# A change to a kernel

A Trainium2 kernel in raw Bass. Each change is traced through the code before it is run; then its result is given, and at the end why.

## The inputs

From the reference program:

~~~python
kernel_name = 'mk_adj_preln_d2_adj_r2_b61508'
_drawn_inputs = setup_inputs
def setup_inputs(seed: int=0):
    np.random.seed(seed)
    _w = jnp.asarray
    def _rec_inputs():
        import jax
        import jax.numpy as jnp
        _gk = jax.random.key(seed)
        x = -0.0003929 + 0.9999 * jax.random.normal(jax.random.fold_in(_gk, 1), (32, 256, 256), jnp.float32)
        _a = jax.random.bernoulli(jax.random.fold_in(_gk, 2), 0.0078125, (32, 256, 256))
        _a = jnp.logical_or(_a, jnp.eye(256, dtype=bool))
        _af = _a.astype(jnp.float32)
        _af = _af * jax.random.uniform(jax.random.fold_in(_gk, 3), (32, 256, 256), jnp.float32, 0.05, 1)
        adj = _af
        return (x, adj)
    x, adj = _rec_inputs()
    def _L0_gnn_setup():
        import jax, jax.numpy as jnp
        import numpy as np
        EPS = 1e-06
        key = jax.random.key(seed)
        k1, k2, k3 = jax.random.split(key, 3)
        B, N, F, O = (8, 2048, 256, 256)
        x = jax.random.normal(k1, (B, N, F), dtype=jnp.float32)
        adj = jax.random.uniform(k2, (B, N, N), dtype=jnp.float32)
        W = jax.random.normal(k3, (O, 2 * F), dtype=jnp.float32) * (1.0 / np.sqrt(2 * F))
        return {'x': x, 'adj': adj, 'W': W}
    _L0_gnn_all = _L0_gnn_setup()
    _L0_gnn_in = {k: v for k, v in _L0_gnn_all.items() if k in ('W',)}
    del _L0_gnn_all
    def _L1_gnn_setup():
        import jax, jax.numpy as jnp
        import numpy as np
        EMBED_DIM = 256
        NUM_HEADS = 8
        HEAD_DIM = EMBED_DIM // NUM_HEADS
        SCALE = HEAD_DIM ** (-0.5)
        B, S = (16, 512)
        key = jax.random.key(seed)
        ks = jax.random.split(key, 12)
        init = lambda k, shape: jax.random.normal(k, shape, dtype=jnp.float32) * EMBED_DIM ** (-0.5)
        return {'x': jax.random.normal(ks[0], (B, S, EMBED_DIM), dtype=jnp.float32), 'adj_matrix': jax.random.uniform(ks[1], (B, S, S), dtype=jnp.float32), 'bond_matrix': jax.random.uniform(ks[2], (B, S, S), dtype=jnp.float32), 'Wq': init(ks[3], (EMBED_DIM, EMBED_DIM)), 'bq': jnp.zeros((EMBED_DIM,), jnp.float32), 'Wk': init(ks[4], (EMBED_DIM, EMBED_DIM)), 'bk': jnp.zeros((EMBED_DIM,), jnp.float32), 'Wv': init(ks[5], (EMBED_DIM, EMBED_DIM)), 'bv': jnp.zeros((EMBED_DIM,), jnp.float32), 'Wo': init(ks[6], (EMBED_DIM, EMBED_DIM)), 'bo': jnp.zeros((EMBED_DIM,), jnp.float32), 'seq_len': S}
    _L1_gnn_all = _L1_gnn_setup()
    _L1_gnn_in = {k: v for k, v in _L1_gnn_all.items() if k in ('Wq', 'bq', 'Wk', 'bk', 'Wv', 'bv', 'Wo', 'bo')}
    del _L1_gnn_all
    return {'x': x, 'adj': adj, 'L0_gnn_W': _L0_gnn_in['W'], 'L1_gnn_Wq': _L1_gnn_in['Wq'], 'L1_gnn_bq': _L1_gnn_in['bq'], 'L1_gnn_Wk': _L1_gnn_in['Wk'], 'L1_gnn_bk': _L1_gnn_in['bk'], 'L1_gnn_Wv': _L1_gnn_in['Wv'], 'L1_gnn_bv': _L1_gnn_in['bv'], 'L1_gnn_Wo': _L1_gnn_in['Wo'], 'L1_gnn_bo': _L1_gnn_in['bo']}
def setup_inputs(seed=0):
    import zlib
    import numpy as np
    out = dict(_drawn_inputs(seed))
    spreads = {'L1_gnn_bq': (0.0, 0.8),
     'L1_gnn_bk': (0.0, 0.8),
     'L1_gnn_bv': (0.0, 0.1),
     'L1_gnn_bo': (0.0, 0.1)}
    factors = {'L1_gnn_Wq': 8.0, 'L1_gnn_Wk': 8.0}
    for name, (base, spread) in spreads.items():
        noise = np.random.default_rng([zlib.crc32(name.encode()), seed]).standard_normal(out[name].shape)
        drawn = base * np.exp(spread * noise) if base else spread * noise
        out[name] = jnp.asarray(drawn.astype(out[name].dtype))
    for name, factor in factors.items():
        out[name] = (out[name] * factor).astype(out[name].dtype)
    return out
~~~

## The kernel

This version passes the check below. Parts that the changes do not touch are left out, as marked.

~~~python
from contextlib import ExitStack
import concourse.bass as bass
from concourse import mybir
ALU = mybir.AluOpType
ACT = mybir.ActivationFunctionType
F32 = mybir.dt.float32
F32R = mybir.dt.float32r
P = 128
N = 256
F = 256
T = N // P
H = 8
D = F // H
G = P // D
LN_EPS = 1e-5
DEG_EPS = 1e-6
SCALE2 = 2.0 * float(D) ** -0.5
LOWEST = -3.0e38
PARTS = ((0, 0), (0, 1), (1, 0))
K_LO, K_HI, Q_HI, Q_LO = range(4)
STACK = ((K_HI, Q_HI), (K_LO, Q_HI), (K_HI, Q_LO))
STACK_ROWS = D * len(STACK)
STACK_INC = 16 * len(STACK)
AHEAD, BEHIND = 4, 3
FIRST_PAIR = 2
def shifted(i, by):
    return (i[0], i[1] + by)
def wait_count(eng, sem, i, per=1, more=0):
    j, c = i
    fixed = per * c + more
    if isinstance(j, int):
        if fixed > 0:
            eng.wait_ge(sem, fixed)
    else:
        assert 2 * per * FIRST_PAIR + fixed > 0
        eng.wait_ge(sem, j * (2 * per) + fixed)
def wait_dma(eng, sems, i, inc=16):
    j, c = i
    sem, fixed = sems[c % 2], inc * (c // 2 + 1)
    if isinstance(j, int):
        if fixed > 0:
            eng.wait_ge(sem, fixed)
    else:
        assert inc * FIRST_PAIR + fixed > 0
        eng.wait_ge(sem, j * inc + fixed)
def pass_waits(eng, s_passed):
    eng.sem_inc(s_passed, 1)
def batch_of(dram, i):
    return dram[i[0] * 2 + i[1]]
def build(nc, x, adjq, adjt, w0, wq, wk, wv, wo, bq, bk, bv, bo, out):
    B = x.shape[0]
    assert B % 2 == 0 and B >= 16 and N == 2 * P and F == 2 * P
    with ExitStack() as ctx:
        def sb(name, shape, dt=F32):
            return ctx.enter_context(nc.sbuf_tensor(name, shape, dt))
        def ps(name):
            return ctx.enter_context(nc.psum_tensor(name, [P, T, 256], F32))
        def sem(name):
            return ctx.enter_context(nc.semaphore(name))
        def sems(name):
            return [sem(f"{name}_of_parity{p}") for p in range(2)]
        w_raw = sb("w_raw", [P, 12, 256])
        w_hi, w_lo = sb("w_hi", [P, 12, 256], F32R), sb("w_lo", [P, 12, 256], F32R)
        W = (w_hi, w_lo)
        W0, WQ, WK, WV, WO = 0, 4, 6, 8, 10
        bq_sb, bk_sb, bv_sb = (sb(n, [P, T]) for n in ("bq_sb", "bk_sb", "bv_sb"))
        bv_wide = sb("bv_wide", [P, T, P])
# ... lines 68 to 73 left out
        adjt_sb = [sb(f"adjt_sb{p}", [P, T, N]) for p in range(2)]
# ... lines 75 to 78 left out
        var1, var2 = sb("var1", [P, T]), sb("var2", [P, T])
        rstd1, rstd2 = sb("rstd1", [P, T]), sb("rstd2", [P, T])
        y1, y2 = sb("y1", [P, T, F]), sb("y2", [P, T, F])
        at = (sb("at_hi", [P, T, N], F32R), sb("at_lo", [P, T, N], F32R))
        h1t = (sb("h1t_hi", [P, T, N], F32R), sb("h1t_lo", [P, T, N], F32R))
        nbr_in = (sb("nbr_in_hi", [P, T, F], F32R), sb("nbr_in_lo", [P, T, F], F32R))
        deg, deg_max, deg_inv = sb("deg", [P, T]), sb("deg_max", [P, T]), sb("deg_inv", [P, T])
        self_part = sb("self_part", [P, T, F])
        l0_sum = sb("l0_sum", [P, T, F])
        x1 = [sb(f"x1_{p}", [P, T, F]) for p in range(2)]
        x1_biased = [sb(f"x1_biased{p}", [P, T, F]) for p in range(2)]
        h2t = (sb("h2t_hi", [P, T, N], F32R), sb("h2t_lo", [P, T, N], F32R))
        kq = [sb(f"kq{p}", [P, 4, T, N], F32R) for p in range(2)]
        kq_stack = [sb(f"kq_stack{p}", [STACK_ROWS, G, 2, T, N], F32R) for p in range(2)]
        v_sb = [sb(f"v_sb{p}", [P, T, F]) for p in range(2)]
# ... lines 94 to 96 left out
        probs = [sb(f"probs{p}", [P, T, N]) for p in range(2)]
        attn = [sb(f"attn{p}", [P, T, N]) for p in range(2)]
        attn_t = sb("attn_t", [P, H, T, N])
        ctxt = (sb("ctxt_hi", [P, T, N], F32R), sb("ctxt_lo", [P, T, N], F32R))
        out_sb = [sb(f"out_sb{p}", [P, T, F]) for p in range(2)]
        ps_s = [ps("ps_s0"), ps("ps_s1")]
        ps_t = [ps("ps_t0"), ps("ps_t1")]
        ps_ctx = ps("ps_ctx")
        ps_front = [ps(f"ps_front{r}") for r in range(3)]
        s_weights_first, s_weights = sem("s_weights_first"), sem("s_weights")
        s_x, s_adjt, s_adjq, s_mask = sems("s_x"), sems("s_adjt"), sems("s_adjq"), sems("s_mask")
        s_stored = sems("s_stored")
# ... lines 109 to 112 left out
        s_w_hi, s_w_lo = sem("s_w_hi"), sem("s_w_lo")
# ... lines 114 to 123 left out
        s_ctx_hi, s_ctx_lo = sem("s_ctx_hi"), sem("s_ctx_lo")
        s_out, s_added = sem("s_out"), sem("s_added")
        s_stats1, s_mv1, s_var1 = sem("s_stats1"), sem("s_mv1"), sem("s_var1")
        s_rstd1, s_y1 = sem("s_rstd1"), sem("s_y1")
        s_at_hi, s_at_lo = sem("s_at_hi"), sem("s_at_lo")
        s_y1t, s_h1t_hi, s_h1t_lo = sem("s_y1t"), sem("s_h1t_hi"), sem("s_h1t_lo")
        s_nbr_in, s_nbr_in_hi, s_nbr_in_lo = sem("s_nbr_in"), sem("s_nbr_in_hi"), sem("s_nbr_in_lo")
        s_self, s_self_copied = sem("s_self"), sem("s_self_copied")
        s_nbr = sem("s_nbr")
        s_deg, s_deg_max, s_deg_inv = sem("s_deg"), sem("s_deg_max"), sem("s_deg_inv")
        s_l0_sum, s_x1 = sem("s_l0_sum"), sem("s_x1")
# ... lines 135 to 137 left out
        s_y2t, s_h2t_hi, s_h2t_lo = sem("s_y2t"), sem("s_h2t_hi"), sem("s_h2t_lo")
        s_q, s_q_hi, s_q_lo = sem("s_q"), sem("s_q_hi"), sem("s_q_lo")
        s_k, s_k_hi, s_k_lo = sem("s_k"), sem("s_k_hi"), sem("s_k_lo")
        s_v, s_v_copied = sem("s_v"), sem("s_v_copied")
        block = ctx.enter_context(nc.Block())
        def there(i, by=0):
            return not isinstance(i[0], int) or 0 <= i[1] + by < B
        def at_start(i, c):
            return isinstance(i[0], int) and i[1] == c
        def head_there(i, g):
            return there(i, g // H)
        def run(eng, iteration):
            last_pair = (B - 2 - AHEAD) // 2
            for c in range(-AHEAD, 2 * FIRST_PAIR):
                iteration((0, c))
            with eng.Fori(FIRST_PAIR, last_pair + 1) as j:
                iteration((j, 0))
                iteration((j, 1))
            for c in range(2 * last_pair + 2, B + BEHIND):
                iteration((0, c))
        @block.sync
        def _(sp):
            def load_weights():
                for dst, src in ((w_raw[:, W0:WQ, :], w0), (bv_sb[:, :], bv)):
                    sp.dma_start(dst, src).then_inc(s_weights_first, 16)
                for dst, src in ((w_raw[:, WO:WO + T, :], wo), (bo_row[:, :], bo), (w_raw[:, WQ:WQ + T, :], wq),
                                 (w_raw[:, WK:WK + T, :], wk), (w_raw[:, WV:WV + T, :], wv),
                                 (bq_sb[:, :], bq), (bk_sb[:, :], bk)):
                    sp.dma_start(dst, src).then_inc(s_weights, 16)
            def stack(m, g):
                for r, (k_part, q_part) in enumerate(STACK):
                    sp.dma_start(kq_stack[m[1] % 2][D * r:D * r + D, g, :, :, :].bitcast(F32),
                                 kq[m[1] % 2][D * g:D * g + D, k_part:q_part + 1:q_part - k_part, :, :].bitcast(F32))\
                      .then_inc(s_stack[g][m[1] % 2], 16)
            def iteration(i):
# ... lines 173 to 192 left out
                if there(i, 3):
                    m = shifted(i, 3)
                    wait_count(sp, s_at_lo, m, 1, -1)
                    pass_waits(sp, s_passed)
                    sp.dma_start(adjt_sb[m[1] % 2][:, :, :], batch_of(adjt, m)).then_inc(s_adjt[m[1] % 2], 16)
                    if at_start(m, 0):
                        load_weights()
# ... lines 200 to 224 left out
        def _(pe):
            mm = nc.tensor.matmul
            def product(dst, stationary, moving, first_s=0, first_m=0):
                for o in range(T):
                    for c in range(T):
                        for n, (a, b) in enumerate(PARTS):
                            last = mm(dst[:, o, :], stationary[a][:, first_s + c, o * P:o * P + P],
                                      moving[b][:, first_m + c, :],
                                      start=(c == 0 and n == 0), stop=(c == T - 1 and n == len(PARTS) - 1))
                return last
            def transposed(dst, src):
                for f in range(T):
                    for t in range(T):
                        last = nc.tensor.transpose(dst[:, f, t * P:t * P + P], src[:, t, f * P:f * P + P], ident[:, :])
                return last
            def bank_read(eng, *readers):
                for s_reader, m in readers:
                    if there(m):
                        wait_count(eng, s_reader, m, 1, 1)
                        return
            def scores(i, g):
                p, ft, j = (i[1] + g // H) % 2, g % H // G, g % G
                wait_count(pe, s_masked, i, H, g - 1)
                if ft == 0:
                    wait_dma(pe, s_stack[j], shifted(i, g // H), STACK_INC)
                for t in range(T):
                    last = mm(ps_s[g % 2][:, t, :], kq_stack[p][:, j, 1, ft, t * P:t * P + P],
                              kq_stack[p][:, j, 0, ft, :],
                              start=True, stop=True)
                last.then_inc(s_scores, 1)
            def attn_transposed(i, g):
                wait_count(pe, s_attn, i, H, g + 1)
                wait_count(pe, s_attn_copied, i, H, g - 1)
                transposed(ps_t[g % 2], attn[g % 2]).then_inc(s_attn_t, 1)
            def context(i, ft):
                for c in range(T):
                    for j in range(G):
                        h = G * ft + j
                        last = mm(ps_ctx[D * j:D * j + D, ft, :], v_sb[i[1] % 2][:, c, D * h:D * h + D],
                                  attn_t[:, h, c, :], start=(c == 0), stop=(c == T - 1))
                return last
            def output_bias():
                pe.wait_ge(s_consts, 2)
                pe.wait_ge(s_weights, 16 * 7)
                pe.wait_ge(s_bv_wide, 1)
                for c in range(T):
                    mm(ps_ctx[:, 0, :], bv_wide[:, c, :], w_raw[:, WO + c, :], start=(c == 0), stop=False)
                mm(ps_ctx[:, 0, :], ones_row[:, :], bo_row[:, :], start=False, stop=True)\
                  .then_inc(s_bias_ready, 1)
            pe.wait_ge(s_ident, 2)
            def iteration(i):
                for g in range(H):
                    if head_there(i, g + 1):
                        scores(i, g + 1)
                    if g == 0 and there(i, -2):
                        m = shifted(i, -2)
                        wait_count(pe, s_ctx_lo, m, 1, 1)
                        bank_read(pe, (s_self_copied, shifted(m, 4)),
                                      (s_v_copied, shifted(m, 2)),
                                      (s_added, shifted(m, -1)))
                        product(ps_front[0], ctxt, W, first_m=WO).then_inc(s_out, 1)
                    if g == 1 and there(i, 3):
                        m = shifted(i, 3)
                        wait_count(pe, s_y1, m, 1, 1)
                        bank_read(pe, (s_k_lo, shifted(m, -2)),
                                      (s_h2t_lo, shifted(m, -2)),
                                      (s_h1t_lo, shifted(m, -1)))
                        transposed(ps_front[2], y1).then_inc(s_y1t, 1)
                    if g == 4 and there(i, -1):
                        m = shifted(i, -1)
                        wait_count(pe, s_attn_copied, m, H, H)
                        context(m, 1).then_inc(s_ctx, 1)
                    if g == 5 and there(i, 3):
                        m = shifted(i, 3)
                        if at_start(m, 0):
                            pe.wait_ge(s_w_lo, 1)
                        wait_count(pe, s_h1t_lo, m, 1, 1)
                        bank_read(pe, (s_v_copied, shifted(m, -2)),
                                      (s_added, shifted(m, -5)),
                                      (s_self_copied, shifted(m, -1)))
                        product(ps_front[0], h1t, W, first_m=W0).then_inc(s_self, 1)
                    if g == 7 and there(i, 2):
                        m = shifted(i, 2)
                        if at_start(m, 0):
                            pe.wait_ge(s_w_hi, 2)
                            pe.wait_ge(s_w_lo, 2)
                        wait_count(pe, s_h2t_lo, m, 1, 1)
                        bank_read(pe, (s_nbr_in_lo, shifted(m, 1)), (s_l0_sum, m), (s_q_lo, shifted(m, -1)))
                        product(ps_front[1], W, h2t, first_s=WQ).then_inc(s_q, 1)
                        wait_count(pe, s_h2t_lo, m, 1, 1)
                        bank_read(pe, (s_h2t_lo, m), (s_h1t_lo, shifted(m, 1)), (s_k_lo, shifted(m, -1)))
                        product(ps_front[2], W, h2t, first_s=WK).then_inc(s_k, 1)
                    if head_there(i, g - 3):
                        attn_transposed(i, g - 3)
                    if g == 0 and there(i, 2):
                        m = shifted(i, 2)
                        if at_start(m, 0):
                            output_bias()
                        wait_count(pe, s_nbr_in_lo, m, 1, 1)
                        wait_count(pe, s_at_hi, m, 1, 1)
                        wait_count(pe, s_at_lo, m, 1, 1)
                        bank_read(pe, (s_q_lo, shifted(m, -1)), (s_nbr_in_lo, m), (s_l0_sum, shifted(m, -1)))
                        product(ps_front[1], at, nbr_in).then_inc(s_nbr, 1)
                    if g == 1 and there(i, 1):
                        m = shifted(i, 1)
                        wait_count(pe, s_h2t_lo, m, 1, 1)
                        bank_read(pe, (s_added, shifted(m, -3)),
                                      (s_self_copied, shifted(m, 1)),
                                      (s_v_copied, shifted(m, -1)))
                        product(ps_front[0], h2t, W, first_m=WV).then_inc(s_v, 1)
                    if g == 2 and there(i, -1):
                        m = shifted(i, -1)
                        wait_count(pe, s_attn_copied, m, H, G)
                        wait_count(pe, s_v_copied, m, 1, 1)
                        wait_count(pe, s_ctx_lo, m, 1, 0)
                        if at_start(m, 0):
                            pe.wait_ge(s_bias_copied, 1)
                        context(m, 0).then_inc(s_ctx_half, 1)
                    if g == 4 and there(i, 3):
                        m = shifted(i, 3)
                        if at_start(m, 0):
                            pe.wait_ge(s_w_hi, 1)
                            pe.wait_ge(s_w_lo, 1)
                        wait_count(pe, s_h1t_lo, m, 1, 1)
                        bank_read(pe, (s_l0_sum, shifted(m, -1)),
                                      (s_q_lo, shifted(m, -2)),
                                      (s_nbr_in_lo, shifted(m, -1)))
                        product(ps_front[1], h1t, W, first_m=W0 + T).then_inc(s_nbr_in, 1)
                    if g == 4 and there(i, 2):
                        m = shifted(i, 2)
                        wait_count(pe, s_y2, m, 1, 1)
                        bank_read(pe, (s_h1t_lo, shifted(m, 1)),
                                      (s_k_lo, shifted(m, -1)),
                                      (s_h2t_lo, shifted(m, -1)))
                        transposed(ps_front[2], y2).then_inc(s_y2t, 1)
            run(pe, iteration)
        @block.scalar
        def _(act):
            copy = ACT.Copy
            act.wait_ge(s_weights_first, 16 * 2)
            nc.scalar.activation(w_hi[:, :WQ, :], w_raw[:, :WQ, :], copy).then_inc(s_w_hi, 1)
            def exponentials(i, g):
                p = g % 2
                wait_count(act, s_negmax, i, H, g + 1)
                wait_count(act, s_attn, i, H, g - 1)
                for t in range(T):
                    last = nc.scalar.activation(probs[p][:, t, :], masked[p][:, t, :], ACT.Exp,
                                                bias=neg_max[:, p, t:t + 1], scale=SCALE2,
                                                accum_out=row_sum[:, p, t:t + 1])
                last.then_inc(s_exp, 1)
            def attn_copy(i, g):
                wait_count(act, s_attn_t, i, H, g + 1)
                used = shifted(i, g // H)
                wait_count(act, s_ctx if g % H >= G else s_ctx_half, used, 1, 0)
                nc.scalar.activation(attn_t[:, g % H, :, :], ps_t[g % 2][:, :, :], copy)\
                  .then_inc(s_attn_copied, 1)
            def iteration(i):
                for g in range(H):
                    if head_there(i, g - 4):
                        attn_copy(i, g - 4)
                    if g == 4 and there(i, -1):
                        m = shifted(i, -1)
                        wait_count(act, s_ctx, m, 1, 1)
                        wait_count(act, s_out, m, 1, 0)
                        nc.scalar.activation(ctxt[0][:, :, :], ps_ctx[:, :, :], copy).then_inc(s_ctx_hi, 1)
                    if g == 4 and there(i, 1):
                        m = shifted(i, 1)
                        wait_count(act, s_v, m, 1, 1)
                        wait_count(act, s_ctx, m, 1, -1)
                        nc.scalar.activation(v_sb[m[1] % 2][:, :, :], ps_front[0][:, :, :], copy)\
                          .then_inc(s_v_copied, 1)
                    if g == 6 and there(i, 3):
                        m = shifted(i, 3)
                        wait_count(act, s_self, m, 1, 1)
                        wait_count(act, s_l0_sum, m, 1, 0)
                        nc.scalar.activation(self_part[:, :, :], ps_front[0][:, :, :], copy)\
                          .then_inc(s_self_copied, 1)
                    if g == 7 and there(i, 2):
                        m = shifted(i, 2)
                        wait_count(act, s_k, m, 1, 1)
                        for f in range(T):
                            last = nc.scalar.activation(kq[m[1] % 2][:, K_HI, f, :], ps_front[2][:, f, :],
                                                        ACT.Identity, bias=bk_sb[:, f:f + 1])
                        last.then_inc(s_k_hi, 1)
                    if head_there(i, g):
                        exponentials(i, g)
                    if g == 1 and there(i, 3):
                        m = shifted(i, 3)
                        wait_count(act, s_y1t, m, 1, 1)
                        wait_count(act, s_self, m, 1, 0)
                        nc.scalar.activation(h1t[0][:, :, :], ps_front[2][:, :, :], ACT.Relu)\
                          .then_inc(s_h1t_hi, 1)
                        if at_start(m, 0):
                            act.wait_ge(s_weights, 16 * 7)
                            nc.scalar.activation(w_hi[:, WQ:, :], w_raw[:, WQ:, :], copy).then_inc(s_w_hi, 1)
                    if g == 4 and there(i, 3):
                        m = shifted(i, 3)
                        wait_count(act, s_nbr_in, m, 1, 1)
                        wait_count(act, s_nbr, m, 1, 0)
                        nc.scalar.activation(nbr_in[0][:, :, :], ps_front[1][:, :, :], copy)\
                          .then_inc(s_nbr_in_hi, 1)
                    if g == 4 and there(i, 2):
                        m = shifted(i, 2)
                        wait_count(act, s_y2t, m, 1, 1)
                        wait_count(act, s_v, m, 1, 0)
                        nc.scalar.activation(h2t[0][:, :, :], ps_front[2][:, :, :], ACT.Relu)\
                          .then_inc(s_h2t_hi, 1)
                    if g == 6 and there(i, 2):
                        m = shifted(i, 2)
                        if at_start(m, 0):
                            act.wait_ge(s_bias_ready, 1)
                            nc.scalar.activation(out_bias[:, :], ps_ctx[:, 0, :], copy)\
                              .then_inc(s_bias_copied, 1)
                        wait_count(act, s_q, m, 1, 1)
                        for head in range(G):
                            wait_dma(act, s_stack[head], shifted(m, -2), STACK_INC)
                        for f in range(T):
                            last = nc.scalar.activation(kq[m[1] % 2][:, Q_HI, f, :], ps_front[1][:, f, :],
                                                        ACT.Identity, bias=bq_sb[:, f:f + 1])
                        last.then_inc(s_q_hi, 1)
            run(act, iteration)
        @block.vector
        def _(dve):
            v = nc.vector
            f32 = lambda ap: ap.bitcast(F32)
            def statistics(m, src, stats, mv, s_stats, s_mv):
                for t in range(T):
                    last = v.bn_stats(stats[:, t, :], src[:, t, :])
                last.then_inc(s_stats, 1)
                wait_count(dve, s_stats, m, 1, 1)
                pass_waits(dve, s_passed)
                for t in range(T):
                    last = v.bn_aggr(mv[:, t, :], stats[:, t, :])
                last.then_inc(s_mv, 1)
            def normalised(dst, src, mv, rstd):
                for t in range(T):
                    last = v.tensor_scalar(dst[:, t, :], src[:, t, :], mv[:, t, 0:1], rstd[:, t:t + 1],
                                           ALU.subtract, ALU.mult)
                return last
            def masked_scores(i, g):
                p, m = g % 2, (i[1] + g // H) % 2
                wait_count(dve, s_scores, i, H, g + 1)
                wait_count(dve, s_exp, i, H, g - 1)
                if g % H == 0:
                    wait_dma(dve, s_mask, shifted(i, g // H))
                pass_waits(dve, s_passed)
                for t in range(T):
                    last = v.tensor_tensor_reduce(out=masked[p][:, t, :], in0=ps_s[p][:, t, :], in1=mask[m][:, t, :],
                                                  scale=1.0, scalar=LOWEST, op0=ALU.mult, op1=ALU.max,
                                                  accum_out=row_max[:, p, t:t + 1])
                last.then_inc(s_masked, 1)
            def inverse_sums(i, g):
                p = g % 2
                wait_count(dve, s_exp, i, H, g + 1)
                wait_count(dve, s_attn, i, H, g - 1)
                v.reciprocal(inv_sum[:, p, :], row_sum[:, p, :]).then_inc(s_inv, 1)
            def iteration(i):
                for g in range(H):
                    if head_there(i, g + 1):
                        masked_scores(i, g + 1)
                    if g == 0 and there(i, -2):
# ... lines 486 to 489 left out
                        v.tensor_tensor(out_sb[m[1] % 2][:, :, :], ps_front[0][:, :, :],
                                        x1_biased[m[1] % 2][:, :, :], ALU.add)\
                         .then_inc(s_added, 1)
                    if g == 0 and there(i, 2):
                        m = shifted(i, 2)
                        wait_count(dve, s_deg_inv, m, 1, 1)
                        wait_count(dve, s_nbr, m, 1, 1)
                        wait_count(dve, s_self_copied, m, 1, 1)
                        for t in range(T):
                            last = v.scalar_tensor_tensor(l0_sum[:, t, :], ps_front[1][:, t, :], deg_inv[:, t:t + 1],
                                                          self_part[:, t, :], ALU.mult, ALU.add)
                        last.then_inc(s_l0_sum, 1)
                    if g == 1 and there(i, 2):
                        m = shifted(i, 2)
                        wait_count(dve, s_l0_sum, m, 1, 1)
                        wait_count(dve, s_x1_biased, m, 1, -1)
                        v.scalar_tensor_tensor(x1[m[1] % 2][:, :, :], l0_sum[:, :, :], 0.0, x_sb[m[1] % 2][:, :, :],
                                               ALU.max, ALU.add).then_inc(s_x1, 1)
                    if g == 2 and there(i, 2):
                        m = shifted(i, 2)
# ... lines 510 to 513 left out
                    if g == 2 and there(i, 3):
                        m = shifted(i, 3)
                        if at_start(m, 0):
# ... lines 517 to 520 left out
                            v.tensor_tensor(w_lo[:, :WQ, :], w_raw[:, :WQ, :], f32(w_hi[:, :WQ, :]), ALU.subtract)\
                              .then_inc(s_w_lo, 1)
                        wait_count(dve, s_h1t_hi, m, 1, 1)
                        v.scalar_tensor_tensor(h1t[1][:, :, :], ps_front[2][:, :, :], 0.0, f32(h1t[0][:, :, :]),
                                               ALU.max, ALU.subtract).then_inc(s_h1t_lo, 1)
                    if g == 3 and there(i, 2):
                        m = shifted(i, 2)
                        wait_count(dve, s_rstd2, m, 1, 1)
                        wait_count(dve, s_y2t, m, 1, 0)
                        normalised(y2, x1[m[1] % 2], mv2, rstd2).then_inc(s_y2, 1)
                    if g == 4 and there(i, 4):
                        m = shifted(i, 4)
# ... lines 533 to 536 left out
                    if g == 5 and there(i, 3):
                        m = shifted(i, 3)
                        wait_count(dve, s_nbr_in_hi, m, 1, 1)
                        v.tensor_tensor(nbr_in[1][:, :, :], ps_front[1][:, :, :], f32(nbr_in[0][:, :, :]), ALU.subtract)\
                         .then_inc(s_nbr_in_lo, 1)
                        if at_start(m, 0):
                            dve.wait_ge(s_w_hi, 2)
                            v.tensor_tensor(w_lo[:, WQ:, :], w_raw[:, WQ:, :], f32(w_hi[:, WQ:, :]), ALU.subtract)\
                              .then_inc(s_w_lo, 1)
                    if g == 5 and there(i, 2):
                        m = shifted(i, 2)
                        wait_count(dve, s_h2t_hi, m, 1, 1)
                        v.scalar_tensor_tensor(h2t[1][:, :, :], ps_front[2][:, :, :], 0.0, f32(h2t[0][:, :, :]),
                                               ALU.max, ALU.subtract).then_inc(s_h2t_lo, 1)
                    if g == 5 and there(i, -1):
                        m = shifted(i, -1)
                        wait_count(dve, s_ctx_hi, m, 1, 1)
                        v.tensor_tensor(ctxt[1][:, :, :], ps_ctx[:, :, :], f32(ctxt[0][:, :, :]), ALU.subtract)\
                         .then_inc(s_ctx_lo, 1)
                    if g == 5 and there(i, 3):
                        m = shifted(i, 3)
# ... lines 558 to 566 left out
                    if g == 6 and there(i, 3):
# ... lines 568 to 570 left out
                        wait_count(dve, s_deg_max, m, 1, 1)
                        wait_count(dve, s_l0_sum, m, 1, 0)
                        v.reciprocal(deg_inv[:, :], deg_max[:, :]).then_inc(s_deg_inv, 1)
                    if g == 7 and there(i, 2):
                        m = shifted(i, 2)
                        wait_count(dve, s_q_hi, m, 1, 1)
                        for f in range(T):
                            last = v.scalar_tensor_tensor(kq[m[1] % 2][:, Q_LO, f, :], ps_front[1][:, f, :], bq_sb[:, f:f + 1],
                                                          f32(kq[m[1] % 2][:, Q_HI, f, :]), ALU.add, ALU.subtract)
                        last.then_inc(s_q_lo, 1)
                        wait_count(dve, s_k_hi, m, 1, 1)
                        for f in range(T):
                            last = v.scalar_tensor_tensor(kq[m[1] % 2][:, K_LO, f, :], ps_front[2][:, f, :], bk_sb[:, f:f + 1],
                                                          f32(kq[m[1] % 2][:, K_HI, f, :]), ALU.add, ALU.subtract)
                        last.then_inc(s_k_lo, 1)
                    if head_there(i, g):
                        inverse_sums(i, g)
            run(dve, iteration)
        @block.gpsimd
        def _(pool):
            gp = nc.gpsimd
            gp.memset(ident[:, :], 0.0).then_inc(s_ident, 1)
            gp.memset(ones_row[:, :], 1.0).then_inc(s_consts, 1)
            gp.memset(minus_half[:, :], -0.5).then_inc(s_consts, 1)
            pool.wait_ge(s_ident, 1)
            gp.affine_select(out=ident[:, :], in_=ident[:, :], compare_op=ALU.not_equal, fill=1.0,
                             base=0, pattern=[[-1, P]], channel_multiplier=1).then_inc(s_ident, 1)
            pool.wait_ge(s_consts, 2)
            def negative_maxima(i, g):
                p = g % 2
                wait_count(pool, s_masked, i, H, g + 1)
                pass_waits(pool, s_passed)
                gp.tensor_scalar(neg_max[:, p, :], row_max[:, p, :], -SCALE2, 0.0, ALU.mult, ALU.add)\
                  .then_inc(s_negmax, 1)
            def normalised_attention(i, g):
                p = g % 2
                wait_count(pool, s_inv, i, H, g + 1)
                wait_count(pool, s_attn_t, i, H, g - 1)
                pass_waits(pool, s_passed)
                for t in range(T):
                    last = gp.tensor_scalar(attn[p][:, t, :], probs[p][:, t, :], inv_sum[:, p, t:t + 1], 0.0,
                                            ALU.mult, ALU.add)
                last.then_inc(s_attn, 1)
            def iteration(i):
                for g in range(H):
                    if g == 3 and there(i, 3):
                        m = shifted(i, 3)
                        wait_dma(pool, s_adjt, m)
                        wait_count(pool, s_nbr, m, 1, 0)
                        pass_waits(pool, s_passed)
                        gp.tensor_scalar(at[0][:, :, :], adjt_sb[m[1] % 2][:, :, :], 1.0, 0.0, ALU.mult, ALU.add)\
                          .then_inc(s_at_hi, 1)
                    if g == 4 and there(i, 2):
                        m = shifted(i, 2)
# ... lines 625 to 632 left out
                    if g == 5 and there(i, 3):
                        m = shifted(i, 3)
                        wait_count(pool, s_at_hi, m, 1, 1)
                        gp.tensor_tensor(at[1][:, :, :], adjt_sb[m[1] % 2][:, :, :], at[0][:, :, :].bitcast(F32),
                                         ALU.subtract).then_inc(s_at_lo, 1)
                    if head_there(i, g - 2):
                        normalised_attention(i, g - 2)
                    if head_there(i, g):
                        negative_maxima(i, g)
                    if g == 1 and there(i):
                        m = i
                        wait_count(pool, s_x1, m, 1, 1)
                        wait_count(pool, s_added, m, 1, -1)
                        if at_start(m, 0):
                            pool.wait_ge(s_bias_copied, 1)
# ... lines 648 to 661 left out
def kernel(x, adj, L0_gnn_W, L1_gnn_Wq, L1_gnn_bq, L1_gnn_Wk, L1_gnn_bk, L1_gnn_Wv, L1_gnn_bv, L1_gnn_Wo, L1_gnn_bo):
# ... lines 663 to 666 left out
    B = x.shape[0]
    def weight(w):
        w = np.asarray(w)
        return np.ascontiguousarray(w.T.reshape(-1, P, w.shape[0]).transpose(1, 0, 2))
    def column(v):
        return np.ascontiguousarray(np.asarray(v).reshape(T, P).T)
# ... lines 673 to 688 left out
    ins = [nc.dram_tensor(name, v.shape, mybir.dt.from_np(v.dtype), kind="ExternalInput").ap()
           for name, v in arrays.items()]
    out = nc.dram_tensor("out", (B, P, T, F), F32, kind="ExternalOutput").ap()
# ... lines 692 to 695 left out
~~~

## The check

Each version is built for the chip and then run in the instruction-level simulator with its race detector on. The run must end, and the outputs must be finite and agree with the reference within bounds. A version can fail by a data race, a semaphore race, a deadlock, NaN or inf, wrong values, a read of memory that it has not written, or a refusal by the build. The simulator fills memory that was never written with NaN and refuses most reads of bytes that still belong to an earlier tile. The race detector takes semaphore waits and drains, with what follows from them, as order. Queue order serves between TensorE's matmuls and transposes, except in the row-tile case below; on another engine it does not order a compute instruction's write after an earlier compute instruction's read, whatever the distance. It also counts as data races, when nothing orders them, two engines on one PSUM bank and 32-partition quadrant, reads included; two matmuls from different row tiles of one tiling mode into one bank and quadrant; and two Pool instructions in which different Q7 cores both read or both write the same 16 partitions, the cores being counted from each operand's start partition. A wait on an engine's compute instruction covers its earlier compute instructions. Most reads of SBUF or PSUM bytes last written under another tensor's name are refused, padding included.

## Change 1, to the kernel above

~~~diff
--- before.py
+++ after.py
@@ -16,7 +16,8 @@
 DEG_EPS = 1e-6
 SCALE2 = 2.0 * float(D) ** -0.5
 LOWEST = -3.0e38
-PARTS = ((0, 0), (0, 1), (1, 0))
+HI, LO = 0, 1
+PARTS = ((HI, HI), (HI, LO), (LO, HI))
 K_LO, K_HI, Q_HI, Q_LO = range(4)
 STACK = ((K_HI, Q_HI), (K_LO, Q_HI), (K_HI, Q_LO))
 STACK_ROWS = D * len(STACK)
@@ -60,8 +61,8 @@
         def sems(name):
             return [sem(f"{name}_of_parity{p}") for p in range(2)]
         w_raw = sb("w_raw", [P, 12, 256])
-        w_hi, w_lo = sb("w_hi", [P, 12, 256], F32R), sb("w_lo", [P, 12, 256], F32R)
-        W = (w_hi, w_lo)
+        W = sb("w_parts", [P, 2, 12, 256], F32R)
+        w_hi, w_lo = W[:, HI, :, :], W[:, LO, :, :]
         W0, WQ, WK, WV, WO = 0, 4, 6, 8, 10
         bq_sb, bk_sb, bv_sb = (sb(n, [P, T]) for n in ("bq_sb", "bk_sb", "bv_sb"))
         bv_wide = sb("bv_wide", [P, T, P])
@@ -79,15 +80,13 @@
         var1, var2 = sb("var1", [P, T]), sb("var2", [P, T])
         rstd1, rstd2 = sb("rstd1", [P, T]), sb("rstd2", [P, T])
         y1, y2 = sb("y1", [P, T, F]), sb("y2", [P, T, F])
-        at = (sb("at_hi", [P, T, N], F32R), sb("at_lo", [P, T, N], F32R))
-        h1t = (sb("h1t_hi", [P, T, N], F32R), sb("h1t_lo", [P, T, N], F32R))
-        nbr_in = (sb("nbr_in_hi", [P, T, F], F32R), sb("nbr_in_lo", [P, T, F], F32R))
+        at, h1t, nbr_in = (sb(n, [P, 2, T, 256], F32R) for n in ("at", "h1t", "nbr_in"))
         deg, deg_max, deg_inv = sb("deg", [P, T]), sb("deg_max", [P, T]), sb("deg_inv", [P, T])
         self_part = sb("self_part", [P, T, F])
         l0_sum = sb("l0_sum", [P, T, F])
         x1 = [sb(f"x1_{p}", [P, T, F]) for p in range(2)]
         x1_biased = [sb(f"x1_biased{p}", [P, T, F]) for p in range(2)]
-        h2t = (sb("h2t_hi", [P, T, N], F32R), sb("h2t_lo", [P, T, N], F32R))
+        h2t = sb("h2t", [P, 2, T, N], F32R)
         kq = [sb(f"kq{p}", [P, 4, T, N], F32R) for p in range(2)]
         kq_stack = [sb(f"kq_stack{p}", [STACK_ROWS, G, 2, T, N], F32R) for p in range(2)]
         v_sb = [sb(f"v_sb{p}", [P, T, F]) for p in range(2)]
@@ -97,12 +96,14 @@
         probs = [sb(f"probs{p}", [P, T, N]) for p in range(2)]
         attn = [sb(f"attn{p}", [P, T, N]) for p in range(2)]
         attn_t = sb("attn_t", [P, H, T, N])
-        ctxt = (sb("ctxt_hi", [P, T, N], F32R), sb("ctxt_lo", [P, T, N], F32R))
+        ctxt = sb("ctxt", [P, 2, T, N], F32R)
         out_sb = [sb(f"out_sb{p}", [P, T, F]) for p in range(2)]
         ps_s = [ps("ps_s0"), ps("ps_s1")]
         ps_t = [ps("ps_t0"), ps("ps_t1")]
         ps_ctx = ps("ps_ctx")
-        ps_front = [ps(f"ps_front{r}") for r in range(3)]
+        ps_front0 = ps("ps_front0")
+        ps_pair = ctx.enter_context(nc.psum_tensor("ps_pair", [P, 2, T, 256], F32))
+        ps_front = [ps_front0, ps_pair[:, 0, :, :], ps_pair[:, 1, :, :]]
         s_weights_first, s_weights = sem("s_weights_first"), sem("s_weights")
         s_x, s_adjt, s_adjq, s_mask = sems("s_x"), sems("s_adjt"), sems("s_adjq"), sems("s_mask")
         s_stored = sems("s_stored")
@@ -128,7 +129,7 @@
         s_at_hi, s_at_lo = sem("s_at_hi"), sem("s_at_lo")
         s_y1t, s_h1t_hi, s_h1t_lo = sem("s_y1t"), sem("s_h1t_hi"), sem("s_h1t_lo")
         s_nbr_in, s_nbr_in_hi, s_nbr_in_lo = sem("s_nbr_in"), sem("s_nbr_in_hi"), sem("s_nbr_in_lo")
-        s_self, s_self_copied = sem("s_self"), sem("s_self_copied")
+        s_self_copied = sem("s_self_copied")
         s_nbr = sem("s_nbr")
         s_deg, s_deg_max, s_deg_inv = sem("s_deg"), sem("s_deg_max"), sem("s_deg_inv")
         s_l0_sum, s_x1 = sem("s_l0_sum"), sem("s_x1")
@@ -228,8 +229,16 @@
                 for o in range(T):
                     for c in range(T):
                         for n, (a, b) in enumerate(PARTS):
-                            last = mm(dst[:, o, :], stationary[a][:, first_s + c, o * P:o * P + P],
-                                      moving[b][:, first_m + c, :],
+                            last = mm(dst[:, o, :], stationary[:, a, first_s + c, o * P:o * P + P],
+                                      moving[:, b, first_m + c, :],
+                                      start=(c == 0 and n == 0), stop=(c == T - 1 and n == len(PARTS) - 1))
+                return last
+            def self_and_nbr_in():
+                for t in range(T):
+                    for c in range(T):
+                        for n, (a, b) in enumerate(PARTS):
+                            last = mm(ps_pair[:, t, :, :], h1t[:, a, c, t * P:t * P + P],
+                                      W[:, b, W0 + c:W0 + c + T + 1:T, :],
                                       start=(c == 0 and n == 0), stop=(c == T - 1 and n == len(PARTS) - 1))
                 return last
             def transposed(dst, src):
@@ -279,7 +288,7 @@
                     if g == 0 and there(i, -2):
                         m = shifted(i, -2)
                         wait_count(pe, s_ctx_lo, m, 1, 1)
-                        bank_read(pe, (s_self_copied, shifted(m, 4)),
+                        bank_read(pe, (s_h2t_lo, shifted(m, 3)),
                                       (s_v_copied, shifted(m, 2)),
                                       (s_added, shifted(m, -1)))
                         product(ps_front[0], ctxt, W, first_m=WO).then_inc(s_out, 1)
@@ -287,22 +296,13 @@
                         m = shifted(i, 3)
                         wait_count(pe, s_y1, m, 1, 1)
                         bank_read(pe, (s_k_lo, shifted(m, -2)),
-                                      (s_h2t_lo, shifted(m, -2)),
+                                      (s_nbr_in_lo, shifted(m, -1)),
                                       (s_h1t_lo, shifted(m, -1)))
                         transposed(ps_front[2], y1).then_inc(s_y1t, 1)
                     if g == 4 and there(i, -1):
                         m = shifted(i, -1)
                         wait_count(pe, s_attn_copied, m, H, H)
                         context(m, 1).then_inc(s_ctx, 1)
-                    if g == 5 and there(i, 3):
-                        m = shifted(i, 3)
-                        if at_start(m, 0):
-                            pe.wait_ge(s_w_lo, 1)
-                        wait_count(pe, s_h1t_lo, m, 1, 1)
-                        bank_read(pe, (s_v_copied, shifted(m, -2)),
-                                      (s_added, shifted(m, -5)),
-                                      (s_self_copied, shifted(m, -1)))
-                        product(ps_front[0], h1t, W, first_m=W0).then_inc(s_self, 1)
                     if g == 7 and there(i, 2):
                         m = shifted(i, 2)
                         if at_start(m, 0):
@@ -312,7 +312,7 @@
                         bank_read(pe, (s_nbr_in_lo, shifted(m, 1)), (s_l0_sum, m), (s_q_lo, shifted(m, -1)))
                         product(ps_front[1], W, h2t, first_s=WQ).then_inc(s_q, 1)
                         wait_count(pe, s_h2t_lo, m, 1, 1)
-                        bank_read(pe, (s_h2t_lo, m), (s_h1t_lo, shifted(m, 1)), (s_k_lo, shifted(m, -1)))
+                        bank_read(pe, (s_nbr_in_lo, shifted(m, 1)), (s_h1t_lo, m), (s_k_lo, shifted(m, -1)))
                         product(ps_front[2], W, h2t, first_s=WK).then_inc(s_k, 1)
                     if head_there(i, g - 3):
                         attn_transposed(i, g - 3)
@@ -329,7 +329,7 @@
                         m = shifted(i, 1)
                         wait_count(pe, s_h2t_lo, m, 1, 1)
                         bank_read(pe, (s_added, shifted(m, -3)),
-                                      (s_self_copied, shifted(m, 1)),
+                                      (s_h2t_lo, m),
                                       (s_v_copied, shifted(m, -1)))
                         product(ps_front[0], h2t, W, first_m=WV).then_inc(s_v, 1)
                     if g == 2 and there(i, -1):
@@ -340,7 +340,7 @@
                         if at_start(m, 0):
                             pe.wait_ge(s_bias_copied, 1)
                         context(m, 0).then_inc(s_ctx_half, 1)
-                    if g == 4 and there(i, 3):
+                    if g == 3 and there(i, 3):
                         m = shifted(i, 3)
                         if at_start(m, 0):
                             pe.wait_ge(s_w_hi, 1)
@@ -349,14 +349,15 @@
                         bank_read(pe, (s_l0_sum, shifted(m, -1)),
                                       (s_q_lo, shifted(m, -2)),
                                       (s_nbr_in_lo, shifted(m, -1)))
-                        product(ps_front[1], h1t, W, first_m=W0 + T).then_inc(s_nbr_in, 1)
-                    if g == 4 and there(i, 2):
+                        bank_read(pe, (s_k_lo, shifted(m, -2)))
+                        self_and_nbr_in().then_inc(s_nbr_in, 1)
+                    if g == 5 and there(i, 2):
                         m = shifted(i, 2)
                         wait_count(pe, s_y2, m, 1, 1)
-                        bank_read(pe, (s_h1t_lo, shifted(m, 1)),
-                                      (s_k_lo, shifted(m, -1)),
+                        bank_read(pe, (s_v_copied, shifted(m, -1)),
+                                      (s_added, shifted(m, -4)),
                                       (s_h2t_lo, shifted(m, -1)))
-                        transposed(ps_front[2], y2).then_inc(s_y2t, 1)
+                        transposed(ps_front[0], y2).then_inc(s_y2t, 1)
             run(pe, iteration)
         @block.scalar
         def _(act):
@@ -386,19 +387,13 @@
                         m = shifted(i, -1)
                         wait_count(act, s_ctx, m, 1, 1)
                         wait_count(act, s_out, m, 1, 0)
-                        nc.scalar.activation(ctxt[0][:, :, :], ps_ctx[:, :, :], copy).then_inc(s_ctx_hi, 1)
+                        nc.scalar.activation(ctxt[:, HI, :, :], ps_ctx[:, :, :], copy).then_inc(s_ctx_hi, 1)
                     if g == 4 and there(i, 1):
                         m = shifted(i, 1)
                         wait_count(act, s_v, m, 1, 1)
                         wait_count(act, s_ctx, m, 1, -1)
                         nc.scalar.activation(v_sb[m[1] % 2][:, :, :], ps_front[0][:, :, :], copy)\
                           .then_inc(s_v_copied, 1)
-                    if g == 6 and there(i, 3):
-                        m = shifted(i, 3)
-                        wait_count(act, s_self, m, 1, 1)
-                        wait_count(act, s_l0_sum, m, 1, 0)
-                        nc.scalar.activation(self_part[:, :, :], ps_front[0][:, :, :], copy)\
-                          .then_inc(s_self_copied, 1)
                     if g == 7 and there(i, 2):
                         m = shifted(i, 2)
                         wait_count(act, s_k, m, 1, 1)
@@ -411,8 +406,8 @@
                     if g == 1 and there(i, 3):
                         m = shifted(i, 3)
                         wait_count(act, s_y1t, m, 1, 1)
-                        wait_count(act, s_self, m, 1, 0)
-                        nc.scalar.activation(h1t[0][:, :, :], ps_front[2][:, :, :], ACT.Relu)\
+                        wait_count(act, s_nbr_in, m, 1, 0)
+                        nc.scalar.activation(h1t[:, HI, :, :], ps_front[2][:, :, :], ACT.Relu)\
                           .then_inc(s_h1t_hi, 1)
                         if at_start(m, 0):
                             act.wait_ge(s_weights, 16 * 7)
@@ -421,13 +416,16 @@
                         m = shifted(i, 3)
                         wait_count(act, s_nbr_in, m, 1, 1)
                         wait_count(act, s_nbr, m, 1, 0)
-                        nc.scalar.activation(nbr_in[0][:, :, :], ps_front[1][:, :, :], copy)\
+                        nc.scalar.activation(nbr_in[:, HI, :, :], ps_pair[:, :, 1, :], copy)\
                           .then_inc(s_nbr_in_hi, 1)
-                    if g == 4 and there(i, 2):
+                        wait_count(act, s_l0_sum, m, 1, 0)
+                        nc.scalar.activation(self_part[:, :, :], ps_pair[:, :, 0, :], copy)\
+                          .then_inc(s_self_copied, 1)
+                    if g == 5 and there(i, 2):
                         m = shifted(i, 2)
                         wait_count(act, s_y2t, m, 1, 1)
                         wait_count(act, s_v, m, 1, 0)
-                        nc.scalar.activation(h2t[0][:, :, :], ps_front[2][:, :, :], ACT.Relu)\
+                        nc.scalar.activation(h2t[:, HI, :, :], ps_front[0][:, :, :], ACT.Relu)\
                           .then_inc(s_h2t_hi, 1)
                     if g == 6 and there(i, 2):
                         m = shifted(i, 2)
@@ -521,7 +519,7 @@
                             v.tensor_tensor(w_lo[:, :WQ, :], w_raw[:, :WQ, :], f32(w_hi[:, :WQ, :]), ALU.subtract)\
                               .then_inc(s_w_lo, 1)
                         wait_count(dve, s_h1t_hi, m, 1, 1)
-                        v.scalar_tensor_tensor(h1t[1][:, :, :], ps_front[2][:, :, :], 0.0, f32(h1t[0][:, :, :]),
+                        v.scalar_tensor_tensor(h1t[:, LO, :, :], ps_front[2][:, :, :], 0.0, f32(h1t[:, HI, :, :]),
                                                ALU.max, ALU.subtract).then_inc(s_h1t_lo, 1)
                     if g == 3 and there(i, 2):
                         m = shifted(i, 2)
@@ -537,21 +535,22 @@
                     if g == 5 and there(i, 3):
                         m = shifted(i, 3)
                         wait_count(dve, s_nbr_in_hi, m, 1, 1)
-                        v.tensor_tensor(nbr_in[1][:, :, :], ps_front[1][:, :, :], f32(nbr_in[0][:, :, :]), ALU.subtract)\
+                        wait_count(dve, s_self_copied, m, 1, 1)
+                        v.tensor_tensor(nbr_in[:, LO, :, :], ps_pair[:, :, 1, :], f32(nbr_in[:, HI, :, :]), ALU.subtract)\
                          .then_inc(s_nbr_in_lo, 1)
                         if at_start(m, 0):
                             dve.wait_ge(s_w_hi, 2)
                             v.tensor_tensor(w_lo[:, WQ:, :], w_raw[:, WQ:, :], f32(w_hi[:, WQ:, :]), ALU.subtract)\
                               .then_inc(s_w_lo, 1)
-                    if g == 5 and there(i, 2):
+                    if g == 6 and there(i, 2):
                         m = shifted(i, 2)
                         wait_count(dve, s_h2t_hi, m, 1, 1)
-                        v.scalar_tensor_tensor(h2t[1][:, :, :], ps_front[2][:, :, :], 0.0, f32(h2t[0][:, :, :]),
+                        v.scalar_tensor_tensor(h2t[:, LO, :, :], ps_front[0][:, :, :], 0.0, f32(h2t[:, HI, :, :]),
                                                ALU.max, ALU.subtract).then_inc(s_h2t_lo, 1)
                     if g == 5 and there(i, -1):
                         m = shifted(i, -1)
                         wait_count(dve, s_ctx_hi, m, 1, 1)
-                        v.tensor_tensor(ctxt[1][:, :, :], ps_ctx[:, :, :], f32(ctxt[0][:, :, :]), ALU.subtract)\
+                        v.tensor_tensor(ctxt[:, LO, :, :], ps_ctx[:, :, :], f32(ctxt[:, HI, :, :]), ALU.subtract)\
                          .then_inc(s_ctx_lo, 1)
                     if g == 5 and there(i, 3):
                         m = shifted(i, 3)
@@ -618,7 +617,7 @@
                         wait_dma(pool, s_adjt, m)
                         wait_count(pool, s_nbr, m, 1, 0)
                         pass_waits(pool, s_passed)
-                        gp.tensor_scalar(at[0][:, :, :], adjt_sb[m[1] % 2][:, :, :], 1.0, 0.0, ALU.mult, ALU.add)\
+                        gp.tensor_scalar(at[:, HI, :, :], adjt_sb[m[1] % 2][:, :, :], 1.0, 0.0, ALU.mult, ALU.add)\
                           .then_inc(s_at_hi, 1)
                     if g == 4 and there(i, 2):
                         m = shifted(i, 2)
@@ -633,7 +632,7 @@
                     if g == 5 and there(i, 3):
                         m = shifted(i, 3)
                         wait_count(pool, s_at_hi, m, 1, 1)
-                        gp.tensor_tensor(at[1][:, :, :], adjt_sb[m[1] % 2][:, :, :], at[0][:, :, :].bitcast(F32),
+                        gp.tensor_tensor(at[:, LO, :, :], adjt_sb[m[1] % 2][:, :, :], at[:, HI, :, :].bitcast(F32),
                                          ALU.subtract).then_inc(s_at_lo, 1)
                     if head_there(i, g - 2):
                         normalised_attention(i, g - 2)
~~~

### Trace

**1. Hunks, in order.**
- `PARTS` is respelled with HI=0, LO=1.
- `w_hi`/`w_lo` become views of `W` [P,2,12,256]. `at`, `h1t`, `nbr_in`, `h2t` and `ctxt` become [P,2,T,256].
- PSUM: `ps_front0`, plus `ps_pair` [P,2,T,256], whose halves are `ps_front[1]` and `ps_front[2]`.
- `s_self` goes. `product` indexes the part dimension. `self_and_nbr_in` is new.
- PE: the bank waits of out, y1t, k and v change. The separate self product goes. The merged product sits at g=3 with one more bank wait. y2t moves to g=5 and `ps_front[0]`.
- ACT: the self copy moves to g=4, after the neighbour copy. h1t waits `s_nbr_in`. h2t moves to g=5.
- DVE: `nbr_in` LO also waits `s_self_copied`. h2t LO moves to g=6 and reads `ps_front[0]`.
- Pool: only the indexing of `at` changes.

**2. Space and names.** Each pair of SBUF tensors becomes one of the same total size, so SBUF does not grow. PSUM: ps_s 2, ps_t 2, ps_ctx 1, ps_front0 1, ps_pair 2 make 8 banks of 2 KiB. `ps_pair` is 4096 bytes per partition, so each first index is one bank. The halves are read under the same tensor name they are written under. `w_hi[:, :WQ, :]` slices a three-dimensional view and keeps its meaning. The generator yields three tensors for three names.

**3. Does the merged matmul compute the right thing?** For c=0 the slice `W0 + c:W0 + c + T + 1:T` is 0:3:2, rows 0 and 2. For c=1 it is 1:4:2, rows 1 and 3. The old calls used rows c (self) and T+c (neighbour). The moving operand is [P,2,256], 512 columns. The output `ps_pair[:, t, :, :]` is 512 fp32, exactly one bank, within the Trainium skill's PSUM rule of one bank per matmul. Index [t,0] holds self and [t,1] holds neighbour. ACT reads `ps_pair[:, :, 1, :]` into `nbr_in` and `ps_pair[:, :, 0, :]` into `self_part`, both indexed by t. `start` falls on the first of six matmuls per t, and each t has its own bank, so no open group loses its bits. The values match.

**4. Bank order of ps_front[0].** In iteration i, PE issues out(i-2) at g0, v(i+1) at g1 and y2t(i+2) at g5.
- out(m): the previous user is y2t(i+1)=m+3, and the wait is on `s_h2t_lo` of m+3. At i=B-1, m+3=B is absent; the last user is v(B-1)=m+2, next in the list. At i=B both are absent, and `s_added` of m-1 covers out(m-1).
- v(m): out(m-3) if present, otherwise y2t(m) from the iteration before. For m=0, i=-1, y2t(0) ran at i=-2. This matches.
- y2t(m): v(m-1) precedes it. Only m=0 lacks it, and then nothing has used the bank.

DVE's h2t LO waits `s_h2t_hi`, so the ACT read is covered too.

**5. Bank order of ps_front[1].** nbr(i+2) g0, merged(i+3) g3, q(i+2) g7. nbr(m) waits q_lo(m-1), or for m=0 nbr_in_lo(0). The merged product waits l0_sum(m-1), the reader of nbr(m-1). q(m) waits nbr_in_lo(m+1), or at m=B-1 l0_sum(m). Could the ACT self copy still be reading? `wait_count(dve, s_self_copied, m, 1, 1)` stands before the LO subtraction that increments `s_nbr_in_lo`, so that semaphore covers both readers. It also keeps ACT and DVE off the same bank at once.

**6. Bank order of ps_front[2].** y1t(i+3) g1, merged(i+3) g3, k(i+2) g7. y1t(m) waits k_lo(m-2); for m=1 that is absent and nbr_in_lo(0) is taken, correctly. The merged product waits h1t_lo(m). k(m) waits nbr_in_lo(m+1).

The tail is suspicious: for m=B-1 the list falls to `s_h1t_lo` of m, though the last user is k(m-1). Is k_lo(B-2) ordered? The line before is `wait_count(pe, s_h2t_lo, m, 1, 1)`. DVE produces h2t_lo(B-1) at i=B-3, g=6, after k_lo(B-2) at i=B-4, g=7. A wait on an engine's compute instruction covers its earlier compute instructions, and k_lo had waited k_hi. The order holds through that line.

**7. SBUF overwrites.**
- `h1t` HI for m waits `s_nbr_in` ≥ m, so merged(m-1), the only PE reader, is done; it had waited h1t_lo(m-1).
- `nbr_in` HI waits nbr(m-1).
- `self_part` waits `s_l0_sum` ≥ m, so l0_sum(m-1) has read it. The reader l0_sum(m) waits s_self_copied m+1.
- `h2t` HI waits `s_v` ≥ m: v(m-1) is issued at g1, after q/k(m-1) in the prior iteration, and PE order covers those.
- `y2` is overwritten after `s_y2t`; `ctxt` is unchanged apart from indexing.

**8. Removed waits.** With the self product go `s_w_lo` ≥1 (the merged product has it, with `s_w_hi` ≥1), the h1t_lo wait (kept) and its bank waits on ps_front[0], no longer written there. With the ACT block go the `s_self` wait, replaced by `s_nbr_in` m+1, and the `s_l0_sum` wait, kept. Lines 517 to 520, 568 to 570, 625 to 632 and others are partly left out; no printed line still names `s_self`.

**9. Deadlock, a middle iteration.** PE g3 issues scores(i,4), then waits h1t_lo from DVE g2, which waits h1t_hi from ACT g1, which waits y1t from PE g1: earlier. ACT g4 waits merged from PE g3. DVE g5 waits the two ACT g4 copies. PE g5 waits v_copied from ACT g4 and y2 from DVE g3. ACT g5 waits y2t from PE g5. DVE g6 first does masked head 7, needing scores from PE g6 and exp 5 from ACT g5, then waits h2t_hi from ACT g5. PE g7 waits h2t_lo from DVE g6, and scores(i+1,0) needs masked head 6 from DVE g5. ACT g6 waits q from PE g7; does PE need anything from ACT after that point before q? scores, h2t_lo and nbr_in_lo all rest on ACT g5 or earlier, so there is no cycle.

**10. First trips and loop.** At i=-3, m=0: y1t runs with no bank wait, DVE g2 writes w_lo part 1 before h1t_lo(0), and merged runs. The second `s_w_lo` comes at DVE g5, before PE g7 of i=-2 needs 2. In the loop every `there` is true and the first list entries are used; they match steps 4 to 6. The most negative new bank wait is k_lo(m-2) at c=3-2, which gives 4+2 > 0, so the assertion holds.

**11. Semaphores.** `s_nbr_in`, `s_self_copied` and `s_h2t_lo` each have one incrementing engine, once per batch in order, so a threshold names one increment.

**12. Weighing.** No fault found. The riskiest new access is the ACT read of both `ps_pair` banks for self beside DVE and the next PE writes. The DVE wait on `s_self_copied` closes it. The k tail at m=B-1 is closed by `s_h2t_lo`. The forecast is a pass; what remains is the left-out lines.

Verdict before the run: it passes the check (chance of passing: 90 in 100).

### Result

The version passed the check. It also gave the right result on a Trainium2 chip.

## Why change 1 passed

A near version failed with a data race:

~~~text
PsumBankConflict: PSUM bank conflict (core 0): DVE READ(ps_pair) and the earlier Activation READ(ps_pair) both use PSUM bank 6, partitions 0-31, and nothing orders them: the earlier instruction is Activation instruction #5 and engine DVE is only synchronized with Activation instructions through #4.
Prior Instruction I-2563 : ACT Activation wait:S[s_nbr_in]>=1 out=[dt.float32@self_part_set:[[512, 128], [1, 512]]] in=[dt.float32@ps_pair_set:[[1024, 128], [512, 2], [1, 256]], 0, 1, 0] func=ActivationFunctionType.Copy  update:S[s_self_copied]++1
[cut]
~~~

From that version to this one (the hunks that bear on the fault; 3 others are left out):

~~~diff
--- before.py
+++ after.py
@@ -397,10 +395,4 @@
                         nc.scalar.activation(v_sb[m[1] % 2][:, :, :], ps_front[0][:, :, :], copy)\
                           .then_inc(s_v_copied, 1)
-                    if g == 5 and there(i, 3):
-                        m = shifted(i, 3)
-                        wait_count(act, s_nbr_in, m, 1, 1)
-                        wait_count(act, s_l0_sum, m, 1, 0)
-                        nc.scalar.activation(self_part[:, :, :], ps_pair[:, :, 0, :], copy)\
-                          .then_inc(s_self_copied, 1)
                     if g == 7 and there(i, 2):
                         m = shifted(i, 2)
@@ -427,4 +419,7 @@
                         nc.scalar.activation(nbr_in[:, HI, :, :], ps_pair[:, :, 1, :], copy)\
                           .then_inc(s_nbr_in_hi, 1)
+                        wait_count(act, s_l0_sum, m, 1, 0)
+                        nc.scalar.activation(self_part[:, :, :], ps_pair[:, :, 0, :], copy)\
+                          .then_inc(s_self_copied, 1)
                     if g == 5 and there(i, 2):
                         m = shifted(i, 2)
@@ -541,4 +536,5 @@
                         m = shifted(i, 3)
                         wait_count(dve, s_nbr_in_hi, m, 1, 1)
+                        wait_count(dve, s_self_copied, m, 1, 1)
                         v.tensor_tensor(nbr_in[:, LO, :, :], ps_pair[:, :, 1, :], f32(nbr_in[:, HI, :, :]), ALU.subtract)\
                          .then_inc(s_nbr_in_lo, 1)
~~~

The merged product makes each `ps_pair` bank hold self and neighbour halves for one t. The ACT copy into `self_part` and DVE's LO subtraction therefore both read both banks. The line that keeps this right is `wait_count(dve, s_self_copied, m, 1, 1)`, placed before the subtraction reading `ps_pair[:, :, 1, :]`.

The near version had the self copy in its own ACT block at g == 5. DVE waited only on `s_nbr_in_hi`, incremented by the preceding neighbour copy. The message fits exactly: the prior instruction I-2563 is that self copy (offset 0, steps 1024/512/1, update `s_self_copied`), ACT's #5, while DVE was synchronized only through #4. The columns are disjoint, yet the bank (6) and partitions 0-31 are the same.

The deciding rule comes from the message and the Trainium skill's PSUM page: two engines on one bank and quadrant collide, reads included. The page says the chip raises an error and readers mostly get wrong data. The near version on a chip: not run.

The same wait lets `s_nbr_in_lo` stand for both readers when TensorE later writes `ps_front[1]` or `ps_front[2]`. Moving the self copy next to the neighbour copy puts it earlier on ACT. The added DVE wait supplies the missing order.

The trace in hindsight. The forecast was right. Step 5 decided it: it asked whether ACT's self copy could still be reading, and closed that with the `s_self_copied` wait, which orders DVE's read and, through `s_nbr_in_lo`, the later PE writes. Step 12 named the same access as riskiest. The tail cases recount: for k at m=B-1 the wait on `s_h2t_lo` follows k_lo(B-2) on DVE. Step 8 noted left-out lines without resting on them. The simulator pass settles the doubt those lines left for the check, and the cycle question of step 9; the chip run gave the right result.

To carry over. When a product is re-laid so that two results share PSUM banks, check that every pair of engines evacuating those banks is ordered, even for reads of disjoint columns. Check too that the semaphore the next TensorE write waits on covers all the readers.
